# A change to a kernel

A Trainium2 kernel in raw Bass. Each change is traced through the code before it is run; then its result is given, and at the end why.

## The inputs

From the reference program:

~~~python
kernel_name = 'mk_seq_postln_d2_jaxref_r8_d3d2a6'
~~~

The reference program's inputs, by name, type and shape:

~~~text
L0_attn_x: float32 [2, 512, 512]
L0_attn_w_qkv: float32 [512, 768]
L0_attn_w_o: float32 [512, 512]
L0_ffn_bases: int8 [4, 512, 512]
L0_ffn_alphas: float32 [4, 512, 1]
L1_attn_in_proj_w: float32 [18560, 512]
L1_attn_conv_w: float32 [10240, 1, 4]
L1_attn_conv_b: float32 [10240]
L1_attn_dt_bias: float32 [128]
L1_attn_A_log: float32 [128]
L1_attn_D: float32 [128]
L1_attn_norm_w: float32 [8192]
L1_attn_out_w: float32 [512, 8192]
L1_ffn_base_W: float32 [512, 512]
L1_ffn_gate_W: float32 [28, 512]
L1_ffn_lora_A: float32 [28, 8, 512]
L1_ffn_lora_B: float32 [28, 512, 8]
~~~

## The kernel

This version passes the check below. Parts that the changes do not touch are left out, as marked.

~~~python
from contextlib import ExitStack
import numpy as np
import concourse.bass as bass
from concourse import mybir
F32 = mybir.dt.float32
F32R = mybir.dt.float32r
BF16 = mybir.dt.bfloat16
I8 = mybir.dt.int8
U32 = mybir.dt.uint32
ALU = mybir.AluOpType
ACT = mybir.ActivationFunctionType
AX_X = mybir.AxisListType.X
P = 128
SEQS, SEQ, DIM = 2, 512, 512
CHUNKS = SEQS * SEQ // P
CPS = SEQ // P
KT = DIM // P
# ... lines 18 to 24 left out
SSM_HEADS, HEAD_P, STATE, GROUPS, TAPS = 128, 64, 128, 8, 4
INNER = SSM_HEADS * HEAD_P
UNIT_HEADS = SSM_HEADS // GROUPS // 2
# ... lines 28 to 30 left out
STEPS = 2 * CHUNKS
# ... lines 32 to 39 left out
    def sb(self, name, shape, dt=F32, side=None):
        return self.ctx.enter_context(self.nc.sbuf_tensor(name, shape, dt, side=side))
    def ps(self, name, shape, dt=F32):
        return self.ctx.enter_context(self.nc.psum_tensor(name, shape, dt))
    def sem(self, name):
        return self.ctx.enter_context(self.nc.semaphore(name))
def wait(eng, sem, value):
    if not (isinstance(value, int) and value <= 0):
        eng.wait_ge(sem, value)
# ... lines 49 to 52 left out
def over(ap, n):
    p, a = ap.shape
    return ap.unsqueeze(2).to_broadcast([p, a, n])
# ... lines 56 to 64 left out
def attention(nc, d, keep):
    with ExitStack() as ctx:
# ... lines 67 to 116 left out
        k_done, exp_done, pv_done = n.sem("key_scores"), n.sem("exp_done"), n.sem("pv_done")
# ... lines 118 to 154 left out
        with nc.Block() as block:
# ... lines 156 to 170 left out
            def _(pe):
# ... lines 172 to 191 left out
                def flip_q(b, par, j):
                    for c in range(CPS):
                        src = qs[:, par, c, 2 * j:2 * j + 2].rearrange("p h n -> p (h n)")
                        last = pe.transpose(pF[0:ROWS, b, c * P:(c + 1) * P], src.bitcast(F32), ident[:])
                    last.then_inc(f_done, 1)
                def flip_k(b, par):
                    for c in range(CPS):
                        src = ks[:, par, c].rearrange("p u n -> p (u n)")
                        last = pe.transpose(pF[0:ROWS, b, c * P:(c + 1) * P], src.bitcast(F32), ident[:])
                    last.then_inc(f_done, 1)
                def flip_max(b):
                    for c in range(CPS):
                        src = mx[:, c].rearrange("p j n -> p (j n)")[:, 0:68]
# ... lines 205 to 289 left out
            def _(act):
                def empty_projection(c):
                    act.wait_ge(proj_done, c + 1)
                    src = (pF if c < CPS else pKO)[:, 2 * (c % 2):2 * (c % 2) + 2].rearrange("p a n -> p (a n)")
# ... lines 294 to 335 left out
            def _(dve):
# ... lines 337 to 369 left out
                def columns(it):
                    dve.wait_ge(*out_of(it, AHEAD[-1]))
                    at = mx[:, :, :, 0:4].rearrange("p c j (h two) -> p (c j) h two", two=2)
                    src = top[:].rearrange("p c (j h) -> p (c j) h", h=2)
# ... lines 374 to 407 left out
            def _(pool):
# ... lines 409 to 435 left out
                def rotate(it, par):
                    if isinstance(it, int):
                        src = qkv[:, it]
                    else:
                        src = qkv[:, bass.ds(it, 1)].rearrange("p a c n -> p (a c) n")
# ... lines 441 to 483 left out
        self.first = [("x", j, 0) for j in range(UT)] + [("bc", 0, 0), ("bc", 0, 1), ("bc", 1, 0)]
# ... lines 485 to 515 left out
            return sems["cb"], g * CHUNKS + event[1] + 1
# ... lines 517 to 533 left out
class Front:
# ... lines 535 to 545 left out
        self.cumB = n.sb("cum_all", [P, UNIT_HEADS, P])
        self.tab = n.sb("tables_in", [P, 2, 3, CHUNKS, 2 * UNIT_HEADS])
# ... lines 548 to 551 left out
        self.in_staged, self.in_cum, self.in_tables = n.sem("in_staged"), n.sem("in_cum"), n.sem("in_tables")
# ... lines 553 to 569 left out
        first = (g + ahead) * 2 * UNIT_HEADS
# ... lines 571 to 578 left out
    def cums(self, sp, cum_rows, g, k, ahead=0):
# ... lines 580 to 582 left out
    def exps(self, sp, exp_rows, dst, sem, g, k):
# ... lines 584 to 604 left out
    def activate(self, act, event, index, par):
        kind, j, b = event
        act.wait_ge(self.taps, (TAPS - 1) * (index + 1))
        if kind == "x":
            dst, src = tile_of(self.X, b, j), self.conv[:, par].rearrange("p (q t) -> p q t", t=P)
        else:
            dst, src = self.BC[:, j, b * SEQ:(b + 1) * SEQ], self.conv[:, par]
# ... lines 612 to 637 left out
class Ahead:
# ... lines 639 to 658 left out
        self.stats_done, self.var_done, self.rstd_done = n.sem("stats4"), n.sem("var4"), n.sem("rstd4")
# ... lines 660 to 666 left out
        for i, (lo, hi) in enumerate(self.HALVES):
            sp.dma_start(self.lora[0:hi - lo, i], w[lo:hi, :]).then_inc(self.in_b4, 16)
    def high_part(self, act, k):
        act.wait_ge(self.in_w4[k], 16)
        act.activation(self.high[k], self.raw[k], ACT.Copy).then_inc(self.w4_high, 1)
    def low_part(self, pool, k, gate_done):
# ... lines 673 to 675 left out
        pool.tensor_tensor(self.low[k], self.raw[k], self.high[k].bitcast(F32), ALU.subtract).then_inc(self.w4_low, 1)
    def moments(self, dve, i, src):
        dve.bn_stats(self.stats[:, i % 2], src).then_inc(self.stats_done, 1)
        dve.wait_ge(self.stats_done, 2 * i + 1)
        dve.bn_aggr(self.mv[:, i], self.stats[:, i % 2]).then_inc(self.stats_done, 1)
        dve.wait_ge(self.stats_done, 2 * i + 2)
        dve.tensor_scalar(self.mv[:, i, 1:2], self.mv[:, i, 1:2], EPS, None, ALU.add).then_inc(self.var_done, 1)
# ... lines 683 to 685 left out
    def norm(self, dve, i, dst, sem):
        dve.wait_ge(self.rstd_done, i + 1)
        dve.tensor_scalar(dst, dst, self.mv[:, i, 0:1], self.rstd[:, i:i + 1], ALU.subtract, ALU.mult).then_inc(sem, 1)
def layer0_tail(nc, d, keep):
    with ExitStack() as ctx:
# ... lines 691 to 702 left out
        head_small = n.sb("head_small", [P, 4])
# ... lines 704 to 708 left out
            aT = n1.sb("srcT", [P, 2, 2, KT, P], F32R)
        dt = n.sb("dt", [P, SEQS * SEQ])
# ... lines 711 to 718 stand in the diff
        in_dt, in_head = n.sem("in_dt"), n.sem("in_head")
        const2 = n.sem("const2")
        flipped, flip_out, mm_done, sum_done = n.sem("flipped"), n.sem("flip_out"), n.sem("mm_done"), n.sem("sum_done")
        stats_done, var_done, rstd_done, norm_done = n.sem("stats_done"), n.sem("var_done"), n.sem("rstd_done"), n.sem("norm2_done")
        high2, w_dt_high, w_dt_low = n.sem("src_high"), n.sem("w_dt_high_done"), n.sem("w_dt_low_done")
        w_lin_high, w_lin_low = n.sem("w_lin_high"), n.sem("w_lin_low")
        dt_done, soft, scan = n.sem("dt_done"), n.sem("softplus_steps"), n.sem("decay_steps")
# ... lines 726 to 728 left out
        def source(stage, c, k):
            if stage == 0:
                b, cc = divmod(c, CPS)
# ... lines 732 to 734 left out
        with nc.Block() as block:
            @block.sync
            def _(sp):
                sp.dma_start(w_dt[:], d["w_dt"]).then_inc(in_dt, 16)
                sp.dma_start(head_small[:, 0:2], d["head_small"]).then_inc(in_head, 16)
# ... lines 740 to 754 left out
                for i in (0, 1):
                    sp.wait_ge(th_out, (i + 1) * CHUNKS)
                    sp.dma_start(keep["table_dram"][:, i], tables[:, i]).then_inc(to_dram, 16)
                sp.dma_start(keep["last_dram"], tables[P - 1:P, 0]).then_inc(to_dram, 16)
# ... lines 759 to 767 left out
            def _(pe):
                fills = 0
                def flip(stage, c):
# ... lines 771 to 773 left out
                    wait(pe, flip_out, fills - 1)
                    for k in range(KT):
                        last = pe.transpose(pT[:, fills % 2, k * P:(k + 1) * P], source(stage, c, k), ident[:])
                    last.then_inc(flipped, 1)
                    fills += 1
                def product(stage, c):
                    i = stage * CHUNKS + c
                    pe.wait_ge(flip_out, i + 1)
# ... lines 782 to 794 left out
                def channels(lo, hi):
                    for i in range(lo, hi):
                        wait(pe, front.taps, (TAPS - 1) * (i - 1))
                        front.project(pe, PLAN.first[i], i % 2, 0, 0)
                pe.wait_ge(flip_out, 3 * CHUNKS)
# ... lines 800 to 802 left out
                for b in range(SEQS):
                    cols = slice(b * SEQ, (b + 1) * SEQ)
                    split_product(pe, pD[:, b], [lambda k, w=w: w[:, k] for w in (dt_high, dt_low)],
                                  [lambda k, x=x: x[:, k, cols] for x in (x_high, x_low)], KT).then_inc(dt_done, 1)
                channels(2, BEFORE_TABLES)
# ... lines 808 to 817 stand in the diff
            def _(act):
                for i in range(3 * CHUNKS):
                    if 2 <= i < 2 + KT:
                        act.activation(w_parts[1][0][:, i - 2], wq_t[:, i - 2], ACT.Copy).then_inc(w_lin_high, 1)
                    if i == CHUNKS:
                        act.wait_ge(in_dt, 16)
                        act.activation(dt_high[:], w_dt[:], ACT.Copy).then_inc(w_dt_high, 1)
                    act.wait_ge(flipped, i + 1)
                    src = pT[:, i % 2].rearrange("p (k t) -> p k t", k=KT)
# ... lines 827 to 832 left out
                    act.activation(dst, src, ACT.Copy).then_inc(high2, 1)
# ... lines 834 to 845 left out
                act.activation(dt[:], both, ACT.Identity, bias=head_small[:, 0:1]).then_inc(soft, 1)
                act.wait_ge(soft, 1)
                act.activation(dabs[:], dt[:], ACT.Abs).then_inc(soft, 1)
                act.wait_ge(soft, 2)
                act.activation(dabs[:], dabs[:], ACT.Exp, scale=-1.0).then_inc(soft, 1)
# ... lines 851 to 865 stand in the diff
                for i in range(BEFORE_TABLES, len(PLAN.first) + 1):
                    channel(i)
            @block.vector
# ... lines 869 to 875 stand in the diff
                    dve.wait_ge(mm_done, i + 1)
                    wait(dve, norm_done, i - CHUNKS + 1)
                    dve.tensor_tensor(dst[:, c], pM[:, i % 2], res[:, c], ALU.add).then_inc(sum_done, 1)
                    dve.wait_ge(sum_done, i + 1)
                    dve.bn_stats(stats[:, i % 2], dst[:, c]).then_inc(stats_done, 1)
                    dve.wait_ge(stats_done, 2 * i + 1)
                    dve.bn_aggr(mv[:, i], stats[:, i % 2]).then_inc(stats_done, 1)
                    dve.wait_ge(stats_done, 2 * i + 2)
                    dve.tensor_scalar(ve[:, i:i + 1], mv[:, i, 1:2], EPS, None, ALU.add).then_inc(var_done, 1)
                def norm(i):
                    stage, c = divmod(i, CHUNKS)
                    dst = x0 if stage == 0 else acc
                    dve.wait_ge(rstd_done, i + 1)
                    dve.tensor_scalar(dst[:, c], dst[:, c], mv[:, i, 0:1], rstd[:, i:i + 1],
                                      ALU.subtract, ALU.mult).then_inc(norm_done, 1)
                def low_part(i):
# ... lines 892 to 898 left out
                    dve.tensor_tensor(low, pT[:, i % 2].rearrange("p (k t) -> p k t", k=KT), high.bitcast(F32),
                                      ALU.subtract).then_inc(flip_out, 1)
# ... lines 901 to 951 left out
class Experts:
# ... lines 953 to 958 left out
        self.pT, self.pB, self.pS, self.pH = banks
# ... lines 960 to 980 left out
        self.flipped, self.flip_out = n.sem("flipped4"), n.sem("flip_out4")
# ... lines 982 to 1008 left out
        for i, (lo, hi) in enumerate(self.ahead.HALVES):
# ... lines 1010 to 1012 left out
        for i, (lo, hi) in enumerate(self.ahead.HALVES):
# ... lines 1014 to 1041 left out
        for i, (lo, hi) in enumerate(self.ahead.HALVES):
# ... lines 1043 to 1058 left out
    def choose(self, dve, c):
# ... lines 1060 to 1076 left out
        dve.tensor_scalar(self.gates[:, par, 0], self.iota[:], p[:, 0:1], p[:, 5:6], ALU.is_equal, ALU.mult).then_inc(self.pick_steps, 1)
        then(dve.tensor_scalar(self.gates[:, par, 1], self.iota[:], p[:, 1:2], p[:, 6:7], ALU.is_equal, ALU.mult), 9)
        dve.scalar_tensor_tensor(self.gates[:, par, 0], self.gates[:, par, 0], 1.0, self.gates[:, par, 1],
                                 ALU.mult, ALU.add).then_inc(self.gate_sum, 1)
        dve.wait_ge(self.gate_sum, c + 1)
        wait(dve, self.hflip, c - 1)
        dve.scalar_tensor_tensor(self.h[:, par].rearrange("p (e r) -> p e r", r=RANK),
                                 self.side[:, par, EXPERTS:].rearrange("p (e r) -> p e r", r=RANK), LORA_SCALE,
                                 over(self.gates[:, par, 0], RANK), ALU.mult, ALU.mult).then_inc(self.h_done, 1)
    def finish(self, dve, c):
        dve.wait_ge(self.base_done, c + 1)
        dve.tensor_tensor(self.z[:, c], self.pB[:, c % 2], self.x3[:, c], ALU.add).then_inc(self.z_done, 1)
# ... lines 1089 to 1100 left out
def mixer(nc, d, keep, out):
    with ExitStack() as ctx:
# ... lines 1103 to 1105 left out
        X, SG, BC, cumB, tab, skip, p_mix = front.X, front.SG, front.BC, front.cumB, front.tab, front.skip, front.p_mix
# ... lines 1107 to 1109 left out
        cb = n.sb("cb", [P, CHUNKS, P])
        causal = n.sb("causal", [P, P])
        decay = keep["wq_t"][:].rearrange("p k n -> p (k n)").rearrange("p (a h t) -> p a h t", a=2, h=UNIT_HEADS)
# ... lines 1113 to 1119 stand in the diff
        ysq = n.sb("y_squares", [P, UT, P])
        one = n.sb("one_column", [P, 1])
        ssq = n.sb("sum_squares", [P, CHUNKS])
# ... lines 1123 to 1128 left out
        p_gate, p_intra = p_gate_intra[:, 0], p_gate_intra[:, 1]
        p_inter, p_state = p_inter_state[:, 0], p_inter_state[:, 1]
        p_out, p_flip = n.ps("p_out", [P, 512]), n.ps("p_flip", [P, 512])
        in_staged, in_cum, in_tables, in_small = front.in_staged, front.in_cum, front.in_tables, front.in_small
        mix_done, taps, conv_done = front.mix_done, front.taps, front.conv_done
        const3 = n.sem("const3")
# ... lines 1135 to 1146 stand in the diff
        st_done, state_steps, state_done = n.sem("st_done"), n.sem("state_steps"), n.sem("state_done")
        intra_done, y_sum, y_done = n.sem("intra_done"), n.sem("y_sum"), n.sem("y_done")
# ... lines 1149 to 1151 left out
        experts = Experts(nc, n, d, keep, out, (p_inter_state, p_gate_intra, p_mix, p_flip))
# ... lines 1153 to 1161 left out
        def n_feeds(g, k):
            return g * (2 * PER_HALF) + sum(feeds(i % CHUNKS) for i in range(k))
        def n_decays(g, k):
            return g * (2 * SEQS * (CPS - 2)) + sum(feeds(i % CHUNKS) and carries(i % CHUNKS) for i in range(k))
        def step(g, k):
            return g * STEPS + k
# ... lines 1168 to 1174 left out
        with nc.Block() as block:
            @block.sync
            def _(sp):
                def group(g, first, last):
                    for k in range(STEPS):
                        half, c = divmod(k, CHUNKS)
                        s = step(g, k)
                        if k + 1 < STEPS or not last:
                            sp.wait_ge(arg_done, s + 1)
                            front.cums(sp, keep["cum_rows"], g, (k + 1) % STEPS, (k + 1) // STEPS)
                        if carries(c):
                            wait(sp, carried_done, n_carries(g, k))
                            front.exps(sp, keep["exp_rows"], ecum, in_exp, g, k)
                        if first and k == 0:
# ... lines 1189 to 1193 left out
                        if k == 2 and not last:
                            sp.wait_ge(exp_done, step(g, 0) + 1)
                            wait(sp, xskip_done, step(g, 0))
# ... lines 1197 to 1217 left out
                        if last and k == 2 * CHUNKS - 3:
                            sp.wait_ge(out_split, 2 * GROUPS * UT)
                            sp.wait_ge(front.x_w_split, 2 * GROUPS * UT)
                            sp.wait_ge(conv_done, PLAN.ready(g, CHUNKS + CPS - 1, ("x", UT - 1, 1)))
                            ahead.load_weights(sp, d["w_experts"])
                        if last and k == 2 * CHUNKS - 1:
                            sp.wait_ge(arg_done, GROUPS * STEPS)
                            ahead.load_lora(sp, d["w_lora_b"])
                groups(sp, group)
                experts.sync(sp)
            @block.tensor
            def _(pe):
                freed = {"taps": taps, "cb": cb_done}
                def flip_x(g, k):
                    c = k % CHUNKS
                    src = chunk_of(X, c // CPS, c % CPS)
                    wait(pe, flip_out, step(g, k))
                    for j in range(UT):
                        m = pe.transpose(p_flip[:, j * P:(j + 1) * P], src[:, j], ident[:])
                    m.then_inc(flip_done, 1)
                def project_out(g, k):
                    s, half = step(g, k), k // CHUNKS
                    if k % CHUNKS == 0:
                        pe.wait_ge(out_split, (g * 2 + half + 1) * UT)
                    pe.wait_ge(y_split, s + 1)
                    wait(pe, out_free, s)
                    split_product(pe, p_out[:], [lambda j, i=i: yT[:, i, j] for i in range(2)],
                                  [lambda j, i=i: wo[:, i, j] for i in range(2)], UT).then_inc(out_done, 1)
                def square_sums(g, k, dst):
                    s = step(g, k)
# ... lines 1248 to 1254 left out
                def project_gate(s):
                    phase, j = gate_tile(s)
                    unit, b = divmod(phase, SEQS)
# ... lines 1258 to 1263 left out
                def group(g, first, last):
                    for k in range(STEPS):
# ... lines 1266 to 1269 left out
                        before = None if first and k == 0 else (g if k else g - 1, (k - 1) % STEPS)
# ... lines 1271 to 1281 left out
                        if c == 0:
                            if before:
                                project_gate(s)
                                project_out(*before)
# ... lines 1286 to 1297 left out
                        else:
# ... lines 1299 to 1302 left out
                            if carries(c):
                                pe.wait_ge(state_done, n_feeds(g, k))
                                wait(pe, xskip_done, s)
# ... lines 1306 to 1308 left out
                                                  state[:, 2 * j:2 * j + 2].rearrange("p h e -> p (h e)"),
                                                  BC[:, 1, cols], start=True, stop=True)
# ... lines 1311 to 1318 stand in the diff
                                pe.wait_ge(cb_done, g * CHUNKS + c + 1)
                            wait(pe, state_done, n_feeds(g, k))
                            pe.matmul(p_state[:], Btok[:, c], xs[:].rearrange("p h e -> p (h e)"),
                                      start=True, stop=True).then_inc(st_done, 1)
# ... lines 1323 to 1337 stand in the diff
                groups(pe, group)
                pe.wait_ge(ms_read, GROUPS * STEPS - 1)
                experts.flip(pe, 0)
                pe.wait_ge(state_done, n_feeds(GROUPS, 0))
                experts.flip(pe, 1)
                project_out(GROUPS - 1, STEPS - 1)
                pe.wait_ge(flip_out, GROUPS * STEPS)
                square_sums(GROUPS - 1, STEPS - 1, p_flip)
# ... lines 1346 to 1350 left out
            def _(act):
                def gate_high_part(unit, j):
# ... lines 1353 to 1355 left out
                    act.activation(wg[:, 0, j].rearrange("p k n -> p (k n)"), staged[:, j], ACT.Copy).then_inc(gate_high, 1)
                def out_high_part(unit, half):
                    act.wait_ge(in_staged, unit * 32 + 32)
                    for j in range(UT):
                        at_ = UT * (TAPS + 1) + j
                        act.activation(wo[:, 0, j], staged[:, j], ACT.Copy, scale=small[:, half, at_:at_ + 1]).then_inc(out_high, 1)
                for j in range(UT):
# ... lines 1363 to 1371 stand in the diff
                    wait(act, out_done, s)
                    act.activation(yT[:, 0].rearrange("p j t -> p (j t)"), p_intra, ACT.Copy).then_inc(y_high, 1)
                def square_y(g, k):
                    act.wait_ge(y_split, step(g, k) + 1)
                    wait(act, ms_mm, step(g, k))
                    act.activation(ysq[:].rearrange("p j t -> p (j t)"), p_intra, ACT.Square).then_inc(sq_done, 1)
                def keep_half(g, k):
                    act.wait_ge(out_done, step(g, k) + 1)
                    wait(act, acc_done, (g - 1) * CHUNKS + k + 1)
                    act.activation(half_out[:, k % CHUNKS], p_out[:], ACT.Copy).then_inc(out_free, 1)
                def scale_out(g, c):
                    act.wait_ge(out_free, step(g, CHUNKS + c) + 1)
                    act.wait_ge(rms_done, g * CHUNKS + c + 1)
                    act.activation(half_out[:, c], half_out[:, c], ACT.Copy, scale=rms[:, c:c + 1]).then_inc(out_scaled, 1)
# ... lines 1386 to 1403 stand in the diff
                    phase, j = gate_tile(s)
                    act.wait_ge(gate_done, s + AHEAD + 1)
# ... lines 1406 to 1408 left out
                def channels_of(e, index, par, g, k):
                    if e[0] == "x":
                        act.wait_ge(xskip_done, step(g, k) + 1)
# ... lines 1412 to 1414 left out
                def group(g, first, last):
                    for k in range(STEPS):
                        half, c = divmod(k, CHUNKS)
                        s = step(g, k)
                        before = None if first and k == 0 else (g if k else g - 1, (k - 1) % STEPS)
                        target = 1 - half if c >= CPS else half
                        convs = [(i, e) for i, e in enumerate(PLAN.events(g, k, last)) if e[0][0] != "cb"]
# ... lines 1422 to 1427 left out
                        if c == 0:
                            if before:
                                late = [e for e in PLAN.events(*before, False) if e[0][0] != "cb"]
                                for e, _, index in late:
                                    channels_of(e, index, PLAN.conv_parity(before[1], e), *before)
                                square_y(*before)
# ... lines 1434 to 1466 left out
                        if c == CHUNKS - 1:
# ... lines 1468 to 1476 left out
                            if not half:
                                keep_half(*before)
# ... lines 1479 to 1485 left out
                        if before[1] < CHUNKS:
                            keep_half(*before)
# ... lines 1488 to 1503 left out
            def _(dve):
                dve.memset(neg_half[:], -0.5).then_inc(const3, 1)
                dve.memset(one[:], 1.0).then_inc(const3, 1)
                def out_low_part(unit, half):
                    for j in range(UT):
                        at_ = UT * (TAPS + 1) + j
# ... lines 1510 to 1533 stand in the diff
                    dve.wait_ge(y_high, step(g, k) + 1)
                    dve.tensor_tensor(yT[:, 1].rearrange("p j t -> p (j t)"), p_intra,
                                      yT[:, 0].rearrange("p j t -> p (j t)").bitcast(F32), ALU.subtract).then_inc(y_split, 1)
                def mean_square(g, k, src=p_inter):
                    half, c = divmod(k, CHUNKS)
                    dve.wait_ge(ms_mm, step(g, k) + 1)
                    if half == 0:
                        dve.tensor_copy(ssq[:, c:c + 1], src[:, 0:1]).then_inc(ms_read, 1)
                        return
                    dve.tensor_scalar(mean_sq[:, c, 0:1], src[:, 0:1], ssq[:, c:c + 1], 1.0 / GROUP_W,
                                      ALU.add, ALU.mult).then_inc(ms_read, 1)
                    dve.wait_ge(ms_read, step(g, k) + 1)
                    dve.tensor_scalar(mean_sq[:, c, 1:2], mean_sq[:, c, 0:1], EPS, None, ALU.add).then_inc(ms_done, 1)
                def out_halves(g, k):
                    c = k % CHUNKS
                    dve.wait_ge(out_done, step(g, k) + 1)
                    dve.tensor_tensor(half_out[:, c], p_out[:], half_out[:, c], ALU.add).then_inc(out_free, 1)
                def out_sum(g, c):
                    dve.wait_ge(out_free, step(g, CHUNKS + c) + 1)
# ... lines 1553 to 1555 left out
                    dve.scalar_tensor_tensor(acc[:, c], half_out[:, c], rms[:, c:c + 1], acc[:, c],
                                             ALU.mult, ALU.add).then_inc(acc_done, 1)
                def skip_part(g, k):
                    half, c = divmod(k, CHUNKS)
                    src = chunk_of(X, c // CPS, c % CPS)
                    for j in range(UT):
                        gain = skip[:, g % 2, half, j:j + 1]
                        if carries(c):
                            m = dve.scalar_tensor_tensor(xskip[:, j], src[:, j], gain, p_inter[:, j * P:(j + 1) * P],
                                                         ALU.mult, ALU.add)
                        else:
                            m = dve.tensor_scalar(xskip[:, j], src[:, j], gain, None, ALU.mult)
                    m.then_inc(xskip_done, 1)
                def make_y(g, k):
                    s, c = step(g, k), k % CHUNKS
                    dve.wait_ge(intra_done, s + 1)
                    dve.wait_ge(xskip_done, s + 1)
                    dve.tensor_tensor(p_intra[:], p_intra[:], xskip[:].rearrange("p j t -> p (j t)"),
                                      ALU.add).then_inc(y_sum, 1)
                    dve.wait_ge(sg_done, (s // CPS + 1) * CPS)
                    dve.wait_ge(y_sum, s + 1)
                    tiles = p_intra.rearrange("p (j t) -> p j t", t=P)
                    dve.tensor_tensor(tiles, tiles, chunk_of(SG, c // CPS, c % CPS), ALU.mult).then_inc(y_done, 1)
# ... lines 1579 to 1584 left out
                def group(g, first, last):
                    for k in range(STEPS):
                        half, c = divmod(k, CHUNKS)
                        s = step(g, k)
                        mine = slice(half * UNIT_HEADS, (half + 1) * UNIT_HEADS)
                        events = PLAN.events(g, k, last)
                        before = None if first and k == 0 else (g if k else g - 1, (k - 1) % STEPS)
                        older = None if first and k < 2 else (g if k > 1 else g - 1, (k - 2) % STEPS)
                        if c == 0 and before:
                            y_low_part(*before)
                        if older:
                            mean_square(*older)
                        if older and older[1] >= CHUNKS:
                            out_halves(*older)
                        if c > 1 and not (last and k == STEPS - 1):
                            arguments(s + 1, (k + 1) % STEPS)
                        if half == 0:
                            bank = PLAN.parity(k, 0)
                            dve.wait_ge(mix_done, events[0][1] + 1)
                            dve.tensor_copy(Btok[:, c], p_mix[:, bank, 0:P])
                            dve.tensor_tensor(cb[:, c], p_mix[:, bank, P:2 * P], causal[:], ALU.mult).then_inc(cb_done, 1)
                        if c < 2:
                            arguments(s + 1, k + 1)
                        if c and before:
                            y_low_part(*before)
                        if carries(c):
                            nc_ = n_carries(g, k)
                            dve.wait_ge(inter_done, nc_ + 1)
                            dve.wait_ge(in_exp, (nc_ + 1) * 32)
                            dve.tensor_tensor(p_inter[:], p_inter[:], ecum[:].rearrange("p j t -> p (j t)"),
                                              ALU.mult).then_inc(carried_done, 1)
                            dve.wait_ge(carried_done, nc_ + 1)
                            skip_part(g, k)
                            if feeds(c):
                                if k == 1:
                                    dve.wait_ge(exps_done, g + 1)
                                dve.tensor_tensor(state[:], state[:], over(exps[:, 1, c, mine], HEAD_P),
                                                  ALU.mult).then_inc(state_steps, 1)
# ... lines 1623 to 1633 stand in the diff
                            for i, (e, fill, index) in enumerate(events):
                                if e[0] != "cb":
# ... lines 1636 to 1650 left out
                        if feeds(c):
                            nf = n_feeds(g, k)
                            flat = state[:].rearrange("p h e -> p (h e)")
                            dve.wait_ge(st_done, nf + 1)
                            if carries(c):
                                dve.wait_ge(state_steps, n_decays(g, k) + 1)
                                dve.tensor_tensor(flat, p_state[:], flat, ALU.add).then_inc(state_done, 1)
# ... lines 1658 to 1669 left out
                mean_square(GROUPS - 1, STEPS - 1, p_flip)
# ... lines 1671 to 1680 left out
            def _(pool):
# ... lines 1682 to 1685 left out
                def gate_low_part(unit, j):
                    pool.wait_ge(gate_high, unit * UT + j + 1)
# ... lines 1688 to 1693 stand in the diff
                    c = k % CHUNKS
                    pool.wait_ge(ms_done, g * CHUNKS + c + 1)
                    pool.tensor_tensor(rms[:, c:c + 1], mean_sq[:, c, 1:2], neg_half[:], ALU.pow).then_inc(rms_done, 1)
                def add_out(g, c):
                    at_ = g * CHUNKS + c
                    pool.wait_ge(out_scaled, at_ + 1)
                    pool.tensor_tensor(acc[:, c], acc[:, c], half_out[:, c], ALU.add).then_inc(acc_done, 1)
                def sum_squares(s):
                    pool.wait_ge(sq_done, s + 1)
                    pool.tensor_tensor(ysq[:, 0:2], ysq[:, 0:2], ysq[:, 2:4], ALU.add).then_inc(sq_sum, 1)
                    pool.wait_ge(sq_sum, s * 2 + 1)
                    pool.tensor_tensor(ysq[:, 0], ysq[:, 0], ysq[:, 1], ALU.add).then_inc(sq_sum, 1)
                def group(g, first, last):
                    for k in range(STEPS):
                        half, c = divmod(k, CHUNKS)
# ... lines 1709 to 1737 stand in the diff
                            add_out(g, c - 3)
                        if k in (1, 2, 3) and not first:
                            add_out(g - 1, CHUNKS - 4 + k)
# ... lines 1741 to 1752 left out
                inverse_rms(GROUPS - 1, STEPS - 2)
                sum_squares(GROUPS * STEPS - 1)
                inverse_rms(GROUPS - 1, STEPS - 1)
# ... lines 1756 to 1760 left out
def build(nc, d, out):
    cum_rows = nc.dram_tensor("cum_rows", [GROUPS, 2, CHUNKS, UNIT_HEADS * P], F32, kind="Internal").ap()
    exp_rows = nc.dram_tensor("exp_rows", [GROUPS, 2, CHUNKS, UNIT_HEADS * P], F32, kind="Internal").ap()
# ... lines 1764 to 1840 left out
~~~

## The check

Each version is built for the chip and then run in the instruction-level simulator with its race detector on. The run must end, and the outputs must be finite and agree with the reference within bounds. A version can fail by a data race, a semaphore race, a deadlock, NaN or inf, wrong values, a read of memory that it has not written, or a refusal by the build. The simulator fills memory that was never written with NaN and refuses most reads of bytes that still belong to an earlier tile.

## Change 1, to the kernel above

~~~diff
--- before.py
+++ after.py
@@ -711,8 +711,7 @@
         dabs = n.sb("dt_abs", [P, SEQS * SEQ])
         cum = n.sb("cum", [P, SEQS * SEQ])
         tables = n.sb("tables", [P, 2, CHUNKS, SSM_HEADS])
-        cumT, log_dtT = tables[:, 0], tables[:, 1]
-        log_dt = dt
+        cumT, dtT = tables[:, 0], tables[:, 1]
         pT = n.ps("pT2", [P, 2, 512])
         pM = n.ps("pM2", [P, 2, 512])
         pD = n.ps("pD2", [P, 2, 512])
@@ -808,10 +807,8 @@
                 pe.wait_ge(scan, CHUNKS + 1)
                 for i in range(2 * CHUNKS):
                     c = i % CHUNKS
-                    if i == CHUNKS:
-                        pe.wait_ge(soft, 6)
                     wait(pe, th_out, i - 1)
-                    src = (cum if i < CHUNKS else log_dt)[:, c * P:(c + 1) * P]
+                    src = (cum if i < CHUNKS else dt)[:, c * P:(c + 1) * P]
                     pe.transpose(pT[:, i % 2, 0:P], src, ident[:]).then_inc(th_done, 1)
                 channels(BEFORE_TABLES, len(PLAN.first))
             @block.scalar
@@ -851,15 +848,12 @@
                 act.wait_ge(soft, 3)
                 act.activation(head_small[:, 2:3], head_small[:, 1:2], ACT.Exp).then_inc(soft, 1)
                 act.activation(dabs[:], dabs[:], ACT.Ln, bias=1.0).then_inc(soft, 1)
-                act.wait_ge(const2, 3)
-                act.wait_ge(stats_done, 4 * CHUNKS + 1)
-                act.activation(log_dt[:], dt[:], ACT.Ln, bias=head_small[:, 3:4]).then_inc(soft, 1)
                 front.activate(act, PLAN.first[0], 0, 0)
                 for i in range(2, BEFORE_TABLES):
                     channel(i)
                 for i in range(2 * CHUNKS):
                     act.wait_ge(th_done, i + 1)
-                    act.activation((cumT if i < CHUNKS else log_dtT)[:, i % CHUNKS], pT[:, i % 2, 0:P],
+                    act.activation((cumT if i < CHUNKS else dtT)[:, i % CHUNKS], pT[:, i % 2, 0:P],
                                    ACT.Copy).then_inc(th_out, 1)
                 act.wait_ge(scan, CHUNKS + 1)
                 act.activation(dabs[:], cum[:], ACT.Exp).then_inc(exp_rows_done, 1)
@@ -869,7 +863,6 @@
             def _(dve):
                 dve.memset(neg_half[:], -0.5).then_inc(const2, 1)
                 dve.memset(ones[:], 1.0).then_inc(const2, 1)
-                dve.memset(head_small[:, 3:4], 1e-30).then_inc(const2, 1)
                 def residual(i):
                     stage, c = divmod(i, CHUNKS)
                     dst, res = x0 if stage == 0 else acc, x0
@@ -1113,7 +1106,10 @@
         logs = n.sb("end_logs", [P, CHUNKS, 2 * UNIT_HEADS])
         exps = n.sb("group_exps", [P, 2, CHUNKS, 2 * UNIT_HEADS])
         state = n.sb("state", [P, UNIT_HEADS, HEAD_P])
-        xtok = n.sb("x_tokens", [P, 2, UNIT_HEADS, HEAD_P])
+        neg = n.sb("minus_cum", [P, 2, CHUNKS, 2 * UNIT_HEADS])
+        dtend = n.sb("group_dt_end", [P, CHUNKS, 2 * UNIT_HEADS])
+        xtok = n.sb("x_tokens", [P, UNIT_HEADS, HEAD_P])
+        xdt = n.sb("x_dt", [P, UNIT_HEADS, HEAD_P])
         xs = n.sb("x_to_state", [P, UNIT_HEADS, HEAD_P])
         xskip = n.sb("x_skip", [P, UT, P])
         ecum = n.sb("exp_cum", [P, UT, P])
@@ -1135,12 +1131,12 @@
         gate_high, gate_split = n.sem("gate_high"), n.sem("gate_split")
         out_high, out_split = n.sem("out_high"), n.sem("out_split")
         y_high = n.sem("y_high")
-        logs_done, exps_done = n.sem("end_logs_done"), n.sem("exps_done")
+        logs_done, exps_done, dtend_done = n.sem("end_logs_done"), n.sem("exps_done"), n.sem("dt_end_done")
         arg_done, exp_done, decay_done = n.sem("arg_done"), n.sem("decay_exp_done"), n.sem("decay_done")
         flip_done, flip_out = n.sem("flip_done"), n.sem("flip_emptied")
         in_exp, y_split = n.sem("in_exp"), n.sem("y_split")
         sq_sum, ms_mm, ms_read = n.sem("squares_summed"), n.sem("ms_product"), n.sem("ms_read")
-        xs_done, xskip_done = n.sem("xs_done"), n.sem("xskip_done")
+        xs_done, xdt_done, xskip_done = n.sem("xs_done"), n.sem("xdt_done"), n.sem("xskip_done")
         gate_done, sg_done = n.sem("gate_done"), n.sem("sg_done")
         cb_done = n.sem("cb_done")
         inter_done, carried_done = n.sem("inter_done"), n.sem("carried_done")
@@ -1311,8 +1307,7 @@
                                 m.then_inc(inter_done, 1)
                             for i, e in convs:
                                 conv_event(i, e)
-                            if c < CHUNKS - 1:
-                                project_out(*before)
+                            project_out(*before)
                         if feeds(c):
                             pe.wait_ge(xs_done, n_feeds(g, k) + 1)
                             if half == 0:
@@ -1323,15 +1318,13 @@
                         if (k + 1) % CPS:
                             flip_x(g, k + 1)
                         pe.wait_ge(decay_done, s + 1)
-                        pe.wait_ge(flip_out, s + 1)
+                        pe.wait_ge(xdt_done, s + 1)
                         wait(pe, sq_done, s)
                         for h in range(UNIT_HEADS):
                             j, a = divmod(h, 2)
-                            m = pe.matmul(p_intra[a * HEAD_P:(a + 1) * HEAD_P, j * P:(j + 1) * P], xtok[:, k % 2, h],
+                            m = pe.matmul(p_intra[a * HEAD_P:(a + 1) * HEAD_P, j * P:(j + 1) * P], xdt[:, h],
                                           decay[:, k % 2, h], start=True, stop=True)
                         m.then_inc(intra_done, 1)
-                        if c == CHUNKS - 1:
-                            project_out(*before)
                         if before:
                             wait(pe, xskip_done, s + 1)
                             square_sums(*before, p_inter)
@@ -1363,9 +1356,8 @@
                     gate_high_part(0, j)
                 def empty_x(g, k):
                     act.wait_ge(flip_done, step(g, k) + 1)
-                    wait(act, intra_done, step(g, k) - 1)
-                    wait(act, xs_done, n_feeds(g, k - 1) if k else n_feeds(g - 1, STEPS - 1))
-                    act.activation(xtok[:, k % 2].rearrange("p h e -> p (h e)"), p_flip[:], ACT.Copy).then_inc(flip_out, 1)
+                    wait(act, xdt_done, step(g, k))
+                    act.activation(xtok[:].rearrange("p h e -> p (h e)"), p_flip[:], ACT.Copy).then_inc(flip_out, 1)
                 def high_y(g, k):
                     s = step(g, k)
                     act.wait_ge(y_done, s + 1)
@@ -1386,18 +1378,19 @@
                 def group_exps(g):
                     act.wait_ge(logs_done, 2 * g + 2)
                     wait(act, state_steps, n_decays(g, 0))
-                    wait(act, xs_done, n_feeds(g, 0))
+                    wait(act, dtend_done, g)
                     act.activation(exps[:, 0].rearrange("p c h -> p (c h)"),
                                    logs[:].rearrange("p c h -> p (c h)"), ACT.Exp)
                     act.activation(exps[:, 1].rearrange("p c h -> p (c h)"),
                                    tab[:, g % 2, 2].rearrange("p c h -> p (c h)"), ACT.Exp).then_inc(exps_done, 1)
                 def decay_exps(s, k, lo=0, hi=UNIT_HEADS):
                     half, c = divmod(k, CHUNKS)
-                    act.wait_ge(arg_done, s + 1)
+                    if lo == 0:
+                        act.wait_ge(arg_done, s + 1)
                     for h in range(lo, hi):
                         head = half * UNIT_HEADS + h
                         m = act.activation(decay[:, k % 2, h], decay[:, k % 2, h], ACT.Exp,
-                                           bias=tab[:, s // STEPS % 2, 1, c, head:head + 1])
+                                           bias=neg[:, s // STEPS % 2, c, head:head + 1])
                     if hi == UNIT_HEADS:
                         m.then_inc(exp_done, 1)
                 def silu_gate(s):
@@ -1510,24 +1503,15 @@
                         dve.wait_ge(out_high, unit * UT + j + 1)
                         dve.scalar_tensor_tensor(wo[:, 1, j], staged[:, j], small[:, half, at_:at_ + 1],
                                                  wo[:, 0, j].bitcast(F32), ALU.mult, ALU.subtract).then_inc(out_split, 1)
-                def end_logs(g):
-                    dve.wait_ge(in_tables, g * 80 + 80)
-                    wait(dve, exps_done, g)
-                    dve.tensor_tensor(logs[:], tab[:, g % 2, 2], tab[:, g % 2, 0], ALU.subtract).then_inc(logs_done, 1)
-                    dve.wait_ge(logs_done, 2 * g + 1)
-                    dve.tensor_tensor(logs[:], logs[:], tab[:, g % 2, 1], ALU.add).then_inc(logs_done, 1)
                 def arguments(s, k):
                     half, c = divmod(k, CHUNKS)
+                    mine = slice(half * UNIT_HEADS, (half + 1) * UNIT_HEADS)
                     dve.wait_ge(in_cum, s * 16 + 16)
                     if k == 0:
                         dve.wait_ge(in_tables, s // STEPS * 80 + 80)
                     wait(dve, intra_done, s - 1)
-                    for h in range(UNIT_HEADS):
-                        head = half * UNIT_HEADS + h
-                        own = tab[:, s // STEPS % 2, 0, c, head:head + 1]
-                        m = dve.tensor_scalar(decay[:, k % 2, h], cumB[:, h], own, own, ALU.min, ALU.subtract)
-                    m.then_inc(arg_done, 1)
-                end_logs(0)
+                    dve.tensor_tensor(decay[:, k % 2], cumB[:], over(tab[:, s // STEPS % 2, 0, c, mine], P),
+                                      ALU.min).then_inc(arg_done, 1)
                 arguments(0, 0)
                 dve.wait_ge(const3, 4)
                 def y_low_part(g, k):
@@ -1623,11 +1607,11 @@
                         else:
                             dve.wait_ge(conv_done, len(PLAN.first) if first and k == 0 else
                                         PLAN.ready(g, k - 1, ("x", UT - 1, c // CPS)))
+                            if not s:
+                                dve.wait_ge(in_tables, 80)
                             skip_part(g, k)
                         if last and half and c > 1:
                             out_sum(g, c - 2)
-                        if k == STEPS - 1 and not last:
-                            end_logs(g + 1)
                         if half and c in (1, 2) and not last:
                             front.bc_high_part(dve, g * 5 + 6, c - 1)
                         def taps_of(events):
@@ -1688,6 +1672,23 @@
                     pool.tensor_tensor(wg[:, 1, j].rearrange("p k n -> p (k n)"), staged[:, j],
                                        wg[:, 0, j].rearrange("p k n -> p (k n)").bitcast(F32),
                                        ALU.subtract).then_inc(gate_split, 1)
+                def end_logs(g):
+                    pool.wait_ge(in_tables, g * 80 + 80)
+                    wait(pool, exps_done, g)
+                    pool.tensor_tensor(logs[:], tab[:, g % 2, 2], tab[:, g % 2, 0], ALU.subtract).then_inc(logs_done, 1)
+                    pool.tensor_scalar(neg[:, g % 2], tab[:, g % 2, 0], -1.0, None, ALU.mult).then_inc(logs_done, 1)
+                def decayed(g, k):
+                    c = k % CHUNKS
+                    pool.wait_ge(exp_done, step(g, k) + 1)
+                    if k < CHUNKS:
+                        pool.wait_ge(cb_done, g * CHUNKS + c + 1)
+                    pool.tensor_tensor(decay[:, k % 2], decay[:, k % 2], cb[:, c].unsqueeze(1).to_broadcast([P, UNIT_HEADS, P]),
+                                       ALU.mult).then_inc(decay_done, 1)
+                def dt_end(g):
+                    pool.wait_ge(exps_done, g + 1)
+                    pool.tensor_tensor(dtend[:], tab[:, g % 2, 1], exps[:, 0], ALU.mult).then_inc(dtend_done, 1)
+                    pool.wait_ge(dtend_done, g + 1)
+                end_logs(0)
                 for j in range(UT):
                     gate_low_part(0, j)
                 def inverse_rms(g, k):
@@ -1709,29 +1710,29 @@
                         s = step(g, k)
                         mine = slice(half * UNIT_HEADS, (half + 1) * UNIT_HEADS)
                         before = (g if k else g - 1, (k - 1) % STEPS)
-                        if k == 0:
-                            pool.wait_ge(exps_done, g + 1)
                         older = (g if k > 1 else g - 1, (k - 2) % STEPS)
                         def to_state():
                             wait(pool, st_done, n_feeds(g, k))
-                            pool.tensor_tensor(xs[:], xtok[:, k % 2], over(exps[:, 0, c, mine], HEAD_P),
+                            pool.tensor_tensor(xs[:], xtok[:], over(dtend[:, c, mine], HEAD_P),
                                                ALU.mult).then_inc(xs_done, 1)
-                        def decayed():
-                            if not (first and k < 2) and older[1] >= CHUNKS:
-                                inverse_rms(*older)
-                            pool.wait_ge(exp_done, s + 1)
-                            if half == 0:
-                                pool.wait_ge(cb_done, g * CHUNKS + c + 1)
-                            pool.tensor_tensor(decay[:, k % 2], decay[:, k % 2],
-                                               cb[:, c].unsqueeze(1).to_broadcast([P, UNIT_HEADS, P]),
-                                               ALU.mult).then_inc(decay_done, 1)
+                        def to_scores():
+                            wait(pool, intra_done, s)
+                            pool.tensor_tensor(xdt[:], xtok[:], over(tab[:, g % 2, 1, c, mine], HEAD_P),
+                                               ALU.mult).then_inc(xdt_done, 1)
+                        if k == 0:
+                            dt_end(g)
                         if c % CPS == 0:
-                            decayed()
+                            decayed(g, k)
+                        pool.wait_ge(flip_out, s + 1)
                         if feeds(c):
-                            pool.wait_ge(flip_out, s + 1)
                             to_state()
+                        to_scores()
+                        if not (first and k < 2) and older[1] >= CHUNKS:
+                            inverse_rms(*older)
                         if c % CPS:
-                            decayed()
+                            decayed(g, k)
+                        if k == STEPS - 2 and not last:
+                            end_logs(g + 1)
                         if not (first and k == 0):
                             sum_squares(s - 1)
                         if half and c > 2 and not last:
~~~

### Trace

1. The hunks, in order.
- layer0 buffers: `log_dt` alias removed; `tables[:, 1]` is now `dtT`.
- layer0 PE: wait on `soft` 6 removed; second half of the transposes reads `dt`.
- layer0 ACT: Ln into `dt`, with waits on `const2` 3 and `stats_done`, removed; the copy goes to `dtT`.
- layer0 DVE: memset of `head_small[:, 3:4]` removed.
- mixer buffers: `neg`, `dtend`, `xdt` added; `xtok` loses a slot.
- semaphores: `dtend_done`, `xdt_done` added.
- PE: `project_out(*before)` moves ahead of the scores at c = 7; the scores read `xdt` after `xdt_done`.
- ACT: `empty_x` waits on `xdt_done`; `group_exps` on `dtend_done`; `decay_exps` uses bias `neg`.
- DVE: `end_logs` leaves; `arguments` is one `min`; an `in_tables` wait is added at s = 0.
- Pool: gains `end_logs`, `dt_end`, `to_scores`; `inverse_rms` moves later.

2. Algebra. Old decay argument: min(cumB, own) − own, bias log dt. New: min(cumB, own), bias −own. The factor dt moves to `xdt = xtok * tab[..., 1, ...]`. State: the old weight was exp(last − cum + log dt); the new one is `dtend` = dt · exp(last − cum). The index s in the tables (0 cum, 1 dt, 2 last) matches the three uses. Values agree.

3. layer0 counts. `soft` rises at Identity, Abs, Exp, Exp of head_small and Ln of dabs: 5. The sixth increment is gone, and its printed wait went with it. `const2` is now 2; its printed wait for 3 is gone too. Is `dt` final when PE transposes it at i = 8? PE has passed `pe.wait_ge(scan, CHUNKS + 1)` first. The DVE lines that finish dt and scan it are left out; the scan consumes dt, so the final dt must precede that count. Nothing printed reads `head_small[:, 3:4]` any more.

4. Shapes and space. UNIT_HEADS = 8, CHUNKS = 8, STEPS = 16. `decay[:, k % 2]` is [P, 8, 128]; `over(tab[..., mine], P)` is [P, 8, 128]; `cumB` is [P, 8, 128]. `dtend` [P, 8, 16] matches `exps[:, 0]`, and `neg[:, g % 2]` matches `tab[:, g % 2, 0]`. All new Pool operands are SBUF, which suits an engine that the Trainium skill (GPSIMD Engine Reference) bars from PSUM. Old xtok was 4096 B; xtok plus xdt is 4096 B; neg 1024 B and dtend 512 B are the growth. The total cannot be formed from the printed lines.

5. `xtok` with one slot. Can `empty_x(s)` overwrite data still being read? It waits for `xdt_done` ≥ s, hence `to_scores(s-1)`. Pool issues `to_state` before `to_scores` in each step. Each core takes the second after its own share of the first, so completion of the second on all cores covers both. At s = 0 no wait is needed; at s = 9, nine increments mean steps 0..8 are finished. Pool reads after `pool.wait_ge(flip_out, s + 1)`. Closed.

6. `xdt`, one slot. Write in step s waits for `intra_done` ≥ s, so the scores of s − 1 have read it. PE waits for `xdt_done` ≥ s + 1. At s = 0 the write is free; at s = 127 it needs 127. Closed on both sides.

7. Does the `xdt` loop close into a cycle? Pool `to_scores(s)` needs intra(s−1), which needs `decay_done` s and `xdt_done` s, both from Pool step s−1, and `sq_done` ≥ s−1. That is `square_y(s-2)`, which needs `ms_mm` s−2, from squares of s−3 summed in Pool step s−2. All are earlier. `flip_x(k+1)` precedes intra(s) on PE and needs `flip_out` s+1, hence `empty_x(s)` and `to_scores(s-1)`. No return to step s.

8. `dtend` and `exps`. Pool waits `exps_done` g+1, writes, then waits its own `dtend_done` g+1 before `to_state`; that wait also meets the Pool rule about other cores. `group_exps(g)` overwrites `exps[:, 0]` after `dtend_done` ≥ g, and `exps[:, 1]` after `state_steps`. The overwrite of `dtend` in the next group waits for `exps_done` g+2, hence for `logs_done` of `end_logs(g+1)`, which Pool issues at k = 14 after the last `to_state` of the group. Closed.

9. `logs`. Pool makes two increments per group, and ACT waits 2g+2. `end_logs(g+1)` at k = 14 waits `exps_done` ≥ g+1, so the old logs have been read. It needs `in_tables` at (g+1)·80+80, loaded from SP's k = 2. Both operations read only tab, so no wait between them is needed.

10. Reload of `tab[(g+1) % 2]` at SP k = 2. The new reader is `to_scores(g-1, 15)`. SP's listed waits are `exp_done` step(g,0)+1 and `xskip_done`. Is step 15 uncovered? In that same trip SP has passed `arg_done` ≥ step(g,2)+1; `arguments` there waits `intra_done` ≥ step(g,1), so intra(g,0), and hence step 15's scores and xdt, are done. Closed.

11. Who orders the write of `neg` before `decay_exps`? `arg_done` comes from DVE and no longer carries `end_logs`. `group_exps(g)` on ACT waits `logs_done` ≥ 2g+2, covering `neg`, provided it comes first. For g = 0 the ACT opening is among the lines left out. For later groups step 0's exps follow `arguments` in DVE step 15, whose own `intra_done` wait is for intra(14), and `end_logs` comes after `decayed(14)`. A second path exists: `square_y(14)` in ACT step 15 waits `ms_mm` for squares of 13, which Pool sums after `end_logs` in step 14. The positions of the calls are left out. This stays open, without a printed fault. The overwrite of `neg` is safe: `decayed` has already waited for the older exps.

12. `inverse_rms(older)` now follows `to_scores`. It needs `flip_out` s+1 first. DVE in the last group waits for rms in `out_sum(g, c-2)`, after `arguments`, `y_low_part` and `skip_part` of its step. At k = 12, flip and empty of chunk 4 rest on convolutions of earlier steps, not on `out_sum`. ACT's `scale_out` position is left out; Pool consumes it at `add_out(g, c - 3)`, an index whose rms came a step earlier.

13. `project_out` at c = 7 now precedes intra(7). It needs `y_split` s and `out_free` s−1. `y_low_part(6)` sits in DVE step 7 behind `arguments(s+1)`, which needs `intra_done` ≥ s, that is intra(6). The product of step 5 was freed earlier. Nothing printed needs intra(7).

14. The DVE wait `in_tables` 80 at s = 0 repeats the one in `arguments(0, 0)`. Pool's opening `end_logs(0)` needs the same 80, already required by DVE before SP's `arg_done` wait. It cannot block.

15. Weighing. No printed line gives a certain fault. The riskiest access is ACT's read of `neg`, closed by `act.wait_ge(logs_done, 2 * g + 2)` if `group_exps` precedes the group's first `decay_exps`; next is the later `inverse_rms`. For `xtok`, `wait(act, xdt_done, step(g, k))` closes the reuse. The forecast is a pass, with the chief residual risk a race on `neg`.

Verdict before the run: it passes the check (chance of passing: 75 in 100).

### Result

The version passed the check. It also gave the right result on a Trainium2 chip.

## Why change 1 passed

A near version produced NaN or inf:

~~~text
NonfiniteError: dt.float32@cum_all_set:[[1024, 128], [1, 128]]_acted has 1869 nonfinite elements, 11.407470703125%
~~~

From that version to this one (the hunks that bear on the fault; 9 others are left out):

~~~diff
--- before.py
+++ after.py
@@ -1387,9 +1387,8 @@
                     half, c = divmod(k, CHUNKS)
                     if lo == 0:
-                        act.wait_ge(in_cum, s * 16 + 16)
-                        wait(act, intra_done, s - 1)
+                        act.wait_ge(arg_done, s + 1)
                     for h in range(lo, hi):
                         head = half * UNIT_HEADS + h
-                        m = act.activation(decay[:, k % 2, h], cumB[:, h], ACT.Exp,
+                        m = act.activation(decay[:, k % 2, h], decay[:, k % 2, h], ACT.Exp,
                                            bias=neg[:, s // STEPS % 2, c, head:head + 1])
                     if hi == UNIT_HEADS:
@@ -1505,11 +1504,14 @@
                         dve.scalar_tensor_tensor(wo[:, 1, j], staged[:, j], small[:, half, at_:at_ + 1],
                                                  wo[:, 0, j].bitcast(F32), ALU.mult, ALU.subtract).then_inc(out_split, 1)
-                def decayed(g, k):
-                    c = k % CHUNKS
-                    dve.wait_ge(exp_done, step(g, k) + 1)
-                    dve.wait_ge(cb_done, g * CHUNKS + (c + 1 if k < CHUNKS else CHUNKS))
-                    dve.scalar_tensor_tensor(decay[:, k % 2], decay[:, k % 2], 1.0,
-                                             cb[:, c].unsqueeze(1).to_broadcast([P, UNIT_HEADS, P]),
-                                             ALU.min, ALU.mult).then_inc(decay_done, 1)
+                def arguments(s, k):
+                    half, c = divmod(k, CHUNKS)
+                    mine = slice(half * UNIT_HEADS, (half + 1) * UNIT_HEADS)
+                    dve.wait_ge(in_cum, s * 16 + 16)
+                    if k == 0:
+                        dve.wait_ge(in_tables, s // STEPS * 80 + 80)
+                    wait(dve, intra_done, s - 1)
+                    dve.tensor_tensor(decay[:, k % 2], cumB[:], over(tab[:, s // STEPS % 2, 0, c, mine], P),
+                                      ALU.min).then_inc(arg_done, 1)
+                arguments(0, 0)
                 dve.wait_ge(const3, 4)
                 def y_low_part(g, k):
~~~

The easiest place to break was the exponential of the decay. Its bias is now `neg`, minus the cum of the partition's own position, so an unclamped argument is cumB − own. That is positive wherever the row's cum lies above the partition's own, and fp32 exp overflows where it is large enough.

This version first takes the smaller of the two: `dve.tensor_tensor(decay[:, k % 2], cumB[:], over(tab[:, s // STEPS % 2, 0, c, mine], P), ALU.min)`. ACT waits `arg_done` and reads that result, so the argument is at most 0, apart from rounding, and exp about 1 at most.

The near version ran `act.activation(decay[:, k % 2, h], cumB[:, h], ACT.Exp, ...)` and clamped afterwards with `decay[:, k % 2], 1.0, ..., ALU.min, ALU.mult`. The message names `cum_all`, the name of `cumB`, with step 1024 and 128 by 128 elements. That is one head's slice, and 1869 of 16384 is 11.407 %. Those elements are likely +inf on the masked side.

The later minimum would turn +inf into 1.0, but the check stops at the activation. The rule is the check's: NaN or inf in an activation's result, as here, is a failure. What the near version gives on a chip was not run.

The dt factor is moved soundly, to `xdt` and `dtend`. The single `xtok` slot is guarded by `wait(act, xdt_done, step(g, k))`.

The trace in hindsight. The forecast was right. Step 2 comes nearest to the deciding place: it writes the new argument as "min(cumB, own), bias −own" and finds the values equal. It does not ask whether the exponential stays finite, so the line that the near run shows to matter was never weighed. Steps 5, 6 and 10 carry the reuse of `xtok`, `xdt` and `tab`, and their counts hold.

Step 11 left open whether `neg` is written before `decay_exps`, since the calls of `group_exps` are left out. The simulator's pass with the race detector settles that for the checker. Steps 3, 9, 12 and 14 also lean partly on left-out lines: the dt scan, the table load, the rms wait in `out_sum` and SP's first load of the tables.

To carry over. When a change rewrites the argument of an exponential whose result is masked later, check that the clamp stands before the exponential and bounds the whole argument, bias included, because this check refuses an inf even where a later minimum would remove it.
